# Two-layer decoder with state-space mixing, cross-attention and ternary feed-forward layers

A Trainium2 kernel in raw Bass, and a series of changes to it. Each change is traced through the code, then its result is given.

Each of the five engines runs its own program in one block, and every cross-engine order is a hand-written semaphore wait held in a `Signal`, whose `at(b, k)` turns a batch index and a step into a count. After a shared setup that loads most of the weights and makes the feed-forward matrices ternary, the kernel overlaps two phases: phase a does the first layer's selective scan for batch `b`, while phase r does attention, feed-forward and the second layer for batch `b - 1`. The phases are Python generators that `both` interleaves, two R steps after each A step, and `round_done` joins all engines between rounds. On VectorE, `Links` numbers the instructions whose results that same engine reads later, so that it waits on its own completions. Matmuls accumulate in the PSUM tensors `G`, `Y` and `R`, and SyncE moves inputs, scan rows and outputs by DMA.

## The inputs

The reference program's inputs, by name, type and shape:

~~~text
x: float32 [4, 512, 256]
ctx_1024: float32 [4, 64, 256]
mask_SxS2_bk0: bool [512, 64]
L0_attn_norm_w: float32 [256]
L0_attn_in_proj_w: float32 [1024, 256]
L0_attn_conv_w: float32 [512, 4]
L0_attn_conv_b: float32 [512]
L0_attn_x_proj_w: float32 [48, 512]
L0_attn_dt_proj_w: float32 [512, 16]
L0_attn_dt_proj_b: float32 [512]
L0_attn_A_log: float32 [512, 16]
L0_attn_Dp: float32 [512]
L0_attn_out_proj_w: float32 [256, 512]
L0_xattn_Wq: float32 [256, 256]
L0_xattn_Wk: float32 [256, 256]
L0_xattn_Wv: float32 [256, 256]
L0_xattn_Wo: float32 [256, 256]
L0_ffn_w_gate: float32 [1024, 256]
L0_ffn_w_up: float32 [1024, 256]
L0_ffn_w_down: float32 [256, 1024]
L1_attn_in_proj_w: float32 [768, 256]
L1_attn_conv_w: float32 [512, 1, 4]
L1_attn_conv_b: float32 [512]
L1_attn_x_proj_w: float32 [128, 512]
L1_attn_dt_proj_w: float32 [512, 512]
L1_attn_dt_proj_b: float32 [512]
L1_attn_A_log: float32 [512, 64]
L1_attn_D: float32 [512]
L1_attn_out_proj_w: float32 [256, 512]
L1_xattn_fm_w: float32 [16, 16]
L1_xattn_fm_b: float32 [16]
L1_xattn_fc_w: float32 [256, 512]
L1_xattn_fc_b: float32 [256]
L1_ffn_ln1_g: float32 [256]
L1_ffn_ln1_b: float32 [256]
L1_ffn_w1: float32 [1024, 256]
L1_ffn_b1: float32 [1024]
L1_ffn_ln2_g: float32 [1024]
L1_ffn_ln2_b: float32 [1024]
L1_ffn_w2: float32 [256, 1024]
L1_ffn_b2: float32 [256]
~~~

## The kernel

This version passes the check below. Parts that the changes do not touch are left out, as marked.

~~~python
import numpy as np
import concourse.bass as bass
from concourse import mybir
from contextlib import ExitStack
P = 128
B, S, D = 4, 512, 256
T = S // P
KD = D // P
E = 512
J = E // P
N = 16
R_DT = 16
DBL = R_DT + 2 * N
TAPS = 4
PAD = TAPS - 1
CTX = 64
HD = 16
HPB = P // HD
PAIRS = HPB // 2
VW = 2 * HD + 1
FF = 1024
KF = FF // P
HALF = FF // 2
NG = 8
SCAN_STEPS = (N // NG) * J * (NG // 2)
MAGIC = 12582912.0
LN2 = 0.6931471805599453
LP_LEAD = -0.008539197696065145
LP_ROOT = 2.485816
LP_PAIRS = ((0.94338271, 1.19595692 ** 2), (-0.41215137, 1.89275996 ** 2), (-1.86992382, 1.38354564 ** 2))
LP_GAIN = -LP_LEAD
class Signal:
    def __init__(self, sem, per):
        self.sem, self.per = sem, per
    def at(self, b, k=None):
        return b * self.per + (self.per if k is None else k)
class Links:
    def __init__(self, eng, steps, b):
        self.eng, self.steps, self.b, self.n = eng, steps, b, 0
    def mark(self, ins):
        ins.then_inc(self.steps.sem, 1)
        self.n += 1
        return self.n
    def wait(self, mark):
        self.eng.wait_ge(self.steps.sem, self.steps.at(self.b, mark))
    def link(self, ins):
        self.wait(self.mark(ins))
    def done(self, what):
        assert self.n == self.steps.per, (what, self.n, self.steps.per)
def decoder(nc, w, out, scratch):
    fp32, bf16, u8 = mybir.dt.float32, mybir.dt.bfloat16, mybir.dt.uint8
    ALU, ACT, AX = mybir.AluOpType, mybir.ActivationFunctionType, mybir.AxisListType
    es = ExitStack()
    with es:
        def sb(name, shape, dt=fp32):
            return es.enter_context(nc.sbuf_tensor(name, shape, dt))
        def signal(name, per=1):
            return Signal(es.enter_context(nc.semaphore(name)), per)
        ident = sb("ident", [P, P])
        ident_h = sb("ident_h", [P, P], bf16)
        head_of = sb("head_of", [P, HPB])
        pair_rows = sb("pair_rows", [HPB, PAIRS, P])
        eye_h = sb("eye_h", [CTX, HPB * CTX], bf16)
        ones = sb("ones", [P, P])
        neg_half = sb("neg_half", [P, T])
# ... lines 66 to 85 left out
        TERN = ("gate", "up", "down", "w1", "w2")
# ... lines 87 to 110 left out
        WORK = 8448
# ... lines 112 to 114 left out
        def part(at, n, dt=fp32, rows=P):
            v = work[0:rows, at:at + n]
            return v if dt is fp32 else v.bitcast(dt)
# ... lines 118 to 129 left out
        def oT(k):
            return oT_b[:, k, :] if k < KD else xrT[:, k - KD, :]
# ... lines 132 to 145 left out
        statt, mvt, rst = sb("statt", [P, 2, 6]), sb("mvt", [P, T, 2]), sb("rst", [P, 2, T])
        stage = [work[:, 0:2048], work[:, 2048:4096], work[:, 4096:6144],
                 u[:, :, :].rearrange("p j s -> p (j s)"), delta[:, :, :].rearrange("p j s -> p (j s)")]
        eye_stage = zs[0:CTX, 0, :]
        maskT_8 = zs[0:CTX, 1, :].bitcast(u8)[:, 0:S]
        mask_8 = zs[:, 2, :].bitcast(u8)[:, 0:T * CTX].rearrange("p (t c) -> p t c", t=T)
        def blocks_of(name):
            return w[name].rearrange("(k p) n -> p k n", p=P)
        LOAD_LIST = [(ident[:], w["ident"]), (head_of[:], w["head_of"]), (pair_rows[:], w["pair_rows"]), (eye_stage, w["eye"]),
                     (maskT_8, w["maskT"]), (mask_8, w["mask"].rearrange("(t p) c -> p t c", p=P)),
                     (w_x0[:], blocks_of("x0T")), (w_dt0[:], w["dt0T"]), (w_out0[:], blocks_of("out0T")),
                     (wq[:], blocks_of("WqT")), (wk[:], blocks_of("WkT")), (wv[:], blocks_of("WvT")), (wo[:], blocks_of("WoT")),
                     (w_in1[:], blocks_of("in1T")), (w_dt1[:], blocks_of("dt1T")), (w_out1[:], blocks_of("out1T")),
                     (w_fc[:], blocks_of("fcT")), (cols[:, 0:23], w["cols"][:, 0:23]), (cols[:, 24:56], w["cols"][:, 23:55]),
                     (bias_rows[0:1, :], w["bias_rows"][0:1, :]), (bias_rows[32:33, :], w["bias_rows"][1:2, :]),
                     (a_neg[:], blocks_of("A_log"))]
        LOAD_LIST += [(dst[:], w[n].partition_broadcast(P)) for dst, n in
                      ((ln1_g, "ln1_g"), (ln1_b, "ln1_b"), (b2, "b2"), (b1, "b1"), (ln2_g, "ln2_g"), (ln2_b, "ln2_b"))]
        LOADS = len(LOAD_LIST)
        G = es.enter_context(nc.psum_tensor("G", [P, 4, S], fp32))
        Y = es.enter_context(nc.psum_tensor("Y", [P, S], fp32))
        R = [es.enter_context(nc.psum_tensor(f"R{i}", [P, S], fp32)) for i in range(3)]
        ld_weights, ld_raw, ld_fm = (Signal(es.enter_context(nc.semaphore(n)), 16) for n in ("ld_weights", "ld_raw", "ld_fm"))
        fm_zero, set_link, w_sums, w_total, a_exp, set_done = (
            signal(n) for n in ("fm_zero", "set_link", "w_sums", "w_total", "a_exp", "set_done"))
        passed = signal("passed")
        round_done = signal("round_done", 5)
        a_v, a_a, a_g = signal("a_vector_link", 22), signal("a_scalar_link", 2), signal("a_gpsimd_link", 2)
        r_v, r_g = signal("r_vector_link", 142), signal("r_gpsimd_link", 15)
        ld_x, ld_win, ld_res, st_bc = signal("ld_x", 16), signal("ld_win", 16), signal("ld_res", 16), signal("st_bc", 16)
        ld_bc = [signal(f"ld_bc{i}", 16 * (N // NG)) for i in range(NG)]
        sq_ready, rms_ready, xs_ready, pads_zero = (signal(n) for n in ("sq_ready", "rms_ready", "xs_ready", "pads_zero"))
        xT_ps, xT_ready = signal("xT_ps", KD), signal("xT_ready", KD)
        in_ps, xi_ready, zth_ready, zs_ready = signal("in_ps", 2 * J), signal("xi_ready", J), signal("zth_ready", J), signal("zs_ready", J)
        conv_ready, xth_ready, xc_ready = signal("conv_ready", J), signal("xth_ready", J), signal("xc_ready", J)
        dbl_ps, dbl_ready, dt_ps, v_ready = signal("dbl_ps"), signal("dbl_ready"), signal("dt_ps", J), signal("v_ready", J)
        w_ready, lp_square, lp_used = signal("w_ready", 2), signal("lp_square", 6), signal("lp_used", 6)
        delta_ready, u_ready, skip_ready = signal("delta_ready", 2), signal("u_ready", 2), signal("skip_ready")
# ... lines 184 to 189 left out
        q_ps, q_ready, kv_ps, kf_ready = signal("q_ps", 2 * KD), signal("q_ready", 2 * KD), signal("kv_ps", 2), signal("kf_ready", 2)
        vbd_zero, vbd_ready, kbd_ready = signal("vbd_zero", 2), signal("vbd_ready", 2), signal("kbd_ready", 2 * KD)
        lg_ps, mx_ready, mt_ps, nmt_ready = signal("lg_ps", 16), signal("mx_ready", 16), signal("mt_ps", 4), signal("nmt_ready", 4)
        st_ps, pt_ready, av_ps, o_ready = (signal(n, 16) for n in ("st_ps", "pt_ready", "av_ps", "o_ready"))
        ot_ps, oT_ready, proj_ps, at_sum = signal("ot_ps", 6), signal("oT_ready", 6), signal("proj_ps", 8), signal("at_sum", 8)
        mv_ready, rs_ready, ln_ready = signal("mv_ready", 6), signal("rs_ready", 6), signal("ln_ready", 6)
        xq_ready, xqt_ps, xqT_ready = signal("xq_ready", 2), signal("xqt_ps", 2), signal("xqT_ready", 2)
        up_ps, gth_ready, up_used = signal("up_ps", 16), signal("gth_ready", 8), signal("up_used", 16)
        hq_ready, hqt_ps, hqT_ready, down_ps, ff_sum = (signal(n, 8) for n in ("hq_ready", "hqt_ps", "hqT_ready", "down_ps", "ff_sum"))
        gelu_ready, mvt_ready, rst_ready, hn_ready, hl_ready = (signal(n, T) for n in ("gelu_ready", "mvt_ready", "rst_ready", "hn_ready", "hl_ready"))
        xln_ready, xb_ready, pads1_zero = signal("xln_ready"), signal("xb_ready"), signal("pads1_zero")
        u_ps, ui_ready, uc_ready, v1_ps, th1_ready, y1_ready, out1_ps, m_sum = (
            signal(n, J) for n in ("u_ps", "ui_ready", "uc_ready", "v1_ps", "th1_ready", "y1_ready", "out1_ps", "m_sum"))
        V, A, G_, PE, SP = nc.vector, nc.scalar, nc.gpsimd, nc.tensor, nc.sync
        Gm = G
        def ts(t, n=P):
            return slice(t * n, (t + 1) * n)
        def tensor_setup(pe):
            pe.wait_ge(w_sums.sem, 1)
            PE.matmul(R[0][:, 0:5], ones[:], w_sum, start=True, stop=True).then_inc(w_total.sem, 1)
            pe.wait_ge(set_done.sem, 1)
        def tensor_a(pe, b):
            pe.wait_ge(xs_ready.sem, xs_ready.at(b))
            for k in range(KD):
                for t in range(T):
                    last = PE.transpose(Gm[:, k, ts(t)], xs[:, t, ts(k)], ident[:])
# ... lines 216 to 249 left out
        def tensor_states(pe, b, s):
            group, at = s // 4, s % 4
            pe.wait_ge(prod_ready.sem, prod_ready.at(b, s + 1))
            if at == 0 and group > 0:
                pe.wait_ge(y_taken.sem, y_taken.at(b, group))
            for i in range(2):
                last = PE.matmul(Y[:], ident[:], prod[:, s % 2, i, :], start=at == 0 and i == 0, stop=at == 3 and i == 1)
            last.then_inc(prod_used.sem, 1)
        def tensor_transpose(pe, b, use, src, ready):
            pe.wait_ge(ready.sem, ready.at(b, use[0]))
            for k in range(KD):
                for t in range(T):
                    last = PE.transpose(R[k][:, ts(t)], src[:, t, ts(k)], ident[:])
                last.then_inc(tr_ps.sem, 1)
        def tensor_attention(pe, b, n, src, ready, use):
            blocks, first_block, tr = (KD, 0, 0) if n == 0 else (2 * KD, KD, 2 * KD)
            F = n + 1
# ... lines 267 to 319 left out
                def scores(i):
                    if i >= 2:
                        pe.wait_ge(pt_ready.sem, pt_ready.at(b, g0 + i - 1))
                    bank = R[i % 2 * 2][:]
                    for f in range(F):
                        PE.matmul(bank, kbd[:, f, ts(i)], qf[:, f, m, :], start=f == 0, stop=False)
                    last = PE.matmul(bank, pair_rows[:, i, :], nmt, start=False, stop=n == 1)
                    if n == 0:
                        last = PE.matmul(bank, eye_h[:, 0:P], mbias[:], start=False, stop=True)
                    last.then_inc(st_ps.sem, 1)
# ... lines 330 to 431 left out
        def tensor_r(pe, b):
            yield from tensor_attention(pe, b, 0, x1, x1_ready, (1,))
            yield from tensor_ff(pe, b, 0)
            yield from tensor_mamba(pe, b)
            yield from tensor_attention(pe, b, 1, xcur, ln_ready, (3,))
            yield
            yield
            yield from tensor_ff(pe, b, 1)
        def scalar_setup(act):
            act.wait_ge(ld_weights.sem, LOADS * 16)
            A.activation(a_neg[:, :, :], a_neg[:, :, :], ACT.Exp).then_inc(a_exp.sem, 1)
            act.wait_ge(set_done.sem, 1)
        def scalar_a(act, b):
            act.wait_ge(ld_x.sem, ld_x.at(b))
# ... lines 446 to 507 left out
        def scalar_transpose(act, b, use):
            for k in range(KD):
                act.wait_ge(tr_ps.sem, tr_ps.at(b, KD * use + k + 1))
                A.activation(xrT[:, k, :], R[k][:], ACT.Copy).then_inc(tr_ready.sem, 1)
        def scalar_attention(act, b, n):
# ... lines 513 to 531 left out
            last.then_inc(kf_ready.sem, 1)
            act.wait_ge(vbd_zero.sem, vbd_zero.at(b, n + 1))
            vps = R[1][:, P:P + D].rearrange("p (g h e) -> p g h e", h=2, e=HD)
            for h in range(2):
# ... lines 536 to 604 left out
        def scalar_r(act, b):
            yield from scalar_attention(act, b, 0)
            yield from scalar_ff(act, b, 0)
            yield from scalar_mamba(act, b)
            yield from scalar_attention(act, b, 1)
            yield
            yield
            yield from scalar_ff(act, b, 1)
        def gpsimd_setup(pool):
            G_.memset(fm[:, :], 0.0).then_inc(fm_zero.sem, 1)
            pool.wait_ge(set_done.sem, 1)
        def inverse_root(pool, b, links, out_, var, tmp, n, ready):
            links.link(G_.tensor_tensor(tmp, var, eps[:, 0:n], ALU.add))
            G_.tensor_tensor(out_, tmp, neg_half[:, 0:n], ALU.pow).then_inc(ready.sem, 1)
# ... lines 619 to 652 left out
        def gate_y(pool, b, j):
            pool.wait_ge(y_taken.sem, y_taken.at(b, J + j + 1))
            G_.tensor_tensor(yacc[:, j, :], yacc[:, j, :], zs[:, j, :], ALU.mult).then_inc(y_gated.sem, 1)
        def gpsimd_norm(pool, b, links, use):
            pool.wait_ge(mv_ready.sem, mv_ready.at(b, use + 1))
            inverse_root(pool, b, links, rs_r[:, 1, :], mv_r[:, :, 1], rs_r[:, 0, :], T, rs_ready)
        def gpsimd_r(pool, b):
# ... lines 660 to 681 left out
            yield
            pool.wait_ge(ln_ready.sem, ln_ready.at(b, 5))
            links.link(G_.tensor_tensor(xln[:, :, :], xln[:, :, :], ln1_g[:, :].unsqueeze(1).to_broadcast([P, T, D]), ALU.mult))
            G_.tensor_tensor(xln[:, :, :], xln[:, :, :], ln1_b[:, :].unsqueeze(1).to_broadcast([P, T, D]), ALU.add).then_inc(xln_ready.sem, 1)
            G_.tensor_tensor(res[:, :, :], xcur[:, :, :], b2[:, :].unsqueeze(1).to_broadcast([P, T, D]), ALU.add).then_inc(xb_ready.sem, 1)
            yield
            yield
# ... lines 689 to 702 left out
        def vector_setup(dve):
            n = [0]
            def link(ins):
                n[0] += 1
                ins.then_inc(set_link.sem, 1)
                dve.wait_ge(set_link.sem, n[0])
            V.memset(ones[:], 1.0)
            V.memset(neg_half[:], -0.5)
            V.memset(eps[:], 1e-5)
            V.memset(decay[:], 0.9)
            for q, (a, _) in enumerate(LP_PAIRS):
                V.memset(lp_bias[:, q:q + 1], a * (LP_GAIN ** 0.5 if q == 0 else 1.0))
            dve.wait_ge(ld_weights.sem, LOADS * 16)
# ... lines 716 to 727 left out
            dve.wait_ge(ld_raw.sem, 5 * 16)
            for i, raw in enumerate(stage):
                last = V.tensor_reduce(w_sum[:, i:i + 1], raw, AX.X, ALU.add, apply_absolute_value=True)
            last.then_inc(w_sums.sem, 1)
            dve.wait_ge(w_total.sem, 1)
            link(V.tensor_scalar(w_mean, R[0][:, 0:5], 1.0 / (D * FF), 1e-5, ALU.mult, ALU.max))
            link(V.reciprocal(w_inv, w_mean))
            for i, raw in enumerate(stage):
                link(V.tensor_scalar(raw, raw, w_inv[:, i:i + 1], 1.0, ALU.mult, ALU.min))
                link(V.tensor_scalar(raw, raw, -1.0, MAGIC, ALU.max, ALU.add))
                last = V.tensor_scalar(tern[i][:], raw, MAGIC, None, ALU.subtract)
            link(last)
            V.memset(mx, 0.0).then_inc(set_done.sem, 1)
        def vector_norm_stats(dve, links, src, marks, stat, mv, ready):
            made = []
            for t in range(T):
                links.wait(marks[t])
                made.append(links.mark(V.bn_stats(stat[:, t, :], src[:, t, :])))
            links.wait(made[-1])
            dve.sem_inc(passed.sem, 1)
            for t in range(T):
                last = V.bn_aggr(mv[:, t, :], stat[:, t, :])
            last.then_inc(ready.sem, 1)
        def vector_norm_apply(dve, dst, src, mv, rs, ready):
            for t in range(T):
                last = V.tensor_scalar(dst[:, t, :], src[:, t, :], mv[:, t, 0:1], rs[:, 1, t:t + 1], ALU.subtract, ALU.mult)
            last.then_inc(ready.sem, 1)
        def vector_a(dve, b, with_r):
            links = Links(dve, a_v, b)
            V.memset(xi[:, :, 0:PAD], 0.0).then_inc(pads_zero.sem, 1)
            dve.wait_ge(pads_zero.sem, pads_zero.at(b))
            yield
            marks = [None] * J
            for tap in range(TAPS):
                for j in range(J):
                    weight, src = conv_w0[:, j * TAPS + tap:j * TAPS + tap + 1], xi[:, j, tap:tap + S]
                    if tap == 0:
                        dve.wait_ge(xi_ready.sem, xi_ready.at(b, j + 1))
                        ins = V.tensor_scalar(xc[:, j, :], src, weight, conv_b0[:, j:j + 1], ALU.mult, ALU.add)
                    else:
                        links.wait(marks[j])
                        ins = V.scalar_tensor_tensor(xc[:, j, :], src, weight, xc[:, j, :], ALU.mult, ALU.add)
                    if tap < TAPS - 1:
                        marks[j] = links.mark(ins)
                    else:
                        ins.then_inc(conv_ready.sem, 1)
            yield
            for j in range(J):
# ... lines 776 to 782 left out
            for h in range(2):
                half = slice(2 * h, 2 * h + 2)
                dve.wait_ge(w_ready.sem, w_ready.at(b, h + 1))
                links.link(V.scalar_tensor_tensor(delta[:, half, :], yacc[:, half, :], -LP_ROOT, yacc[:, half, :], ALU.add, ALU.mult))
                for q, (_, c) in enumerate(LP_PAIRS):
                    n = 3 * h + q
                    dve.wait_ge(lp_square.sem, lp_square.at(b, n + 1))
# ... lines 790 to 815 left out
            for t in range(T):
                dve.wait_ge(out0_ps.sem, out0_ps.at(b, t + 1))
                marks.append(links.mark(V.scalar_tensor_tensor(x1[:, t, :], xres[:, t, :], 2.0, Gm[:, t, 0:D], ALU.mult, ALU.add)))
            vector_norm_stats(dve, links, x1, marks, stat_a, mv_a, mv_a_ready)
            yield
# ... lines 821 to 824 left out
        def times_c(dve, b, s):
            slot = s % 4 * 2
            dve.wait_ge(h_ready.sem, h_ready.at(b, s + 1))
            if s == 0:
                dve.wait_ge(skip_ready.sem, skip_ready.at(b))
                dve.wait_ge(u_ready.sem, u_ready.at(b))
            if s >= 2:
                dve.wait_ge(prod_used.sem, prod_used.at(b, s - 1))
            V.tensor_tensor(prod[:, s % 2, :, :], Gm[:, s % 2 * 2:s % 2 * 2 + 2, :], bc[:, slot:slot + 2, 1, :], ALU.mult).then_inc(prod_ready.sem, 1)
        def take_y(dve, b, group):
            j = group % J
            dve.wait_ge(prod_used.sem, prod_used.at(b, 4 * group + 4))
            if group >= J:
                dve.wait_ge(y_taken.sem, y_taken.at(b, group - J + 1))
            V.tensor_tensor(yacc[:, j, :], yacc[:, j, :], Y[:], ALU.add).then_inc(y_taken.sem, 1)
        def vector_attention(dve, b, n, src, links, use):
            F, W = n + 1, HD * (n + 1)
            yield
            yield
            for h in range(2):
                own, other = vbd[CTX * h:CTX * h + CTX, :, h, :], vbd[CTX * h:CTX * h + CTX, :, 1 - h, :]
                V.memset(other, 0.0)
                if n == 0:
                    V.memset(own[:, :, HD:2 * HD], 0.0)
                last = V.memset(own[:, :, 2 * HD:], 1.0)
            last.then_inc(vbd_zero.sem, 1)
            for m in range(KD):
                if m == 0:
                    dve.wait_ge(kf_ready.sem, kf_ready.at(b, n + 1))
                else:
                    dve.wait_ge(st_ps.sem, st_ps.at(b, 8 * n + 4))
                for f in range(F):
                    last = V.tensor_tensor(kbd[:, f, :].rearrange("p (h c) -> p h c", c=CTX),
                                           kf[:, f, m:m + 1, :].to_broadcast([P, HPB, CTX]),
                                           head_of[:, :].unsqueeze(2).to_broadcast([P, HPB, CTX]), ALU.mult)
                last.then_inc(kbd_ready.sem, 1)
                if m == 0:
                    yield
                for t in range(T):
                    g = 8 * n + 4 * m + t
                    dve.wait_ge(lg_ps.sem, lg_ps.at(b, g + 1))
                    V.tensor_reduce(mx[:, t, :], R[t % 2 * 2][:].rearrange("p (h c) -> p h c", c=CTX), AX.X, ALU.max, negate=True).then_inc(mx_ready.sem, 1)
                yield
                yield
                for i in range(PAIRS):
                    g = 8 * n + 4 * m + i
                    dve.wait_ge(av_ps.sem, av_ps.at(b, g + 1))
                    av = R[1][:, 0:T * 2 * VW].rearrange("p (t h e) -> p t h e", t=T, h=2)
                    links.link(V.reciprocal(rden[:, g % 2, :, :], av[:, :, :, 2 * HD]))
                    if n == 0:
                        links.link(V.tensor_tensor(rden[:, g % 2, :, :], rden[:, g % 2, :, :], any_key[:, :].unsqueeze(2).to_broadcast([P, T, 2]), ALU.mult))
                    if (n == 0 and m == 1 and i == 0) or (n == 1 and i % 2 == 0 and (m, i) != (0, 0)):
                        dve.wait_ge(ot_ps.sem, ot_ps.at(b, 1 if n == 0 else KD + 2 * m + i // 2))
                    at = 2 * W * (i if n == 0 else i % 2)
                    V.tensor_tensor(o[:, :, at:at + 2 * W].rearrange("p t (h e) -> p t h e", h=2), av[:, :, :, 0:W],
                                    rden[:, g % 2, :, :].unsqueeze(3).to_broadcast([P, T, 2, W]), ALU.mult).then_inc(o_ready.sem, 1)
                    yield
            for t in range(T):
                dve.wait_ge(proj_ps.sem, proj_ps.at(b, T * n + t + 1))
                V.tensor_tensor(res[:, t, :], src[:, t, :], R[t % 2 * 2][:, 0:D], ALU.add).then_inc(at_sum.sem, 1)
            dve.wait_ge(at_sum.sem, at_sum.at(b, T * n + T))
            norm_stats_r(dve, b, links, res, use)
            yield
            dve.wait_ge(rs_ready.sem, rs_ready.at(b, use + 1))
            vector_norm_apply(dve, xcur, res, mv_r, rs_r, ln_ready)
            yield
        def norm_stats_r(dve, b, links, src, use):
            made = [links.mark(V.bn_stats(stat_r[:, t, :], src[:, t, :])) for t in range(T)]
            links.wait(made[-1])
            dve.sem_inc(passed.sem, 1)
            for t in range(T):
                last = V.bn_aggr(mv_r[:, t, :], stat_r[:, t, :])
            last.then_inc(mv_ready.sem, 1)
        def vector_mamba(dve, b, links):
            V.memset(up[:, :, 0:PAD], 0.0).then_inc(pads1_zero.sem, 1)
            yield
            dve.wait_ge(pads1_zero.sem, pads1_zero.at(b))
            for pair in range(J // 2):
                marks = {}
                for tap in range(TAPS):
                    for j in (2 * pair, 2 * pair + 1):
                        weight, src = conv_w1[:, j * TAPS + tap:j * TAPS + tap + 1], up[:, j % 2, tap:tap + S]
                        if tap == 0:
                            dve.wait_ge(ui_ready.sem, ui_ready.at(b, j + 1))
                            ins = V.tensor_scalar(uc[:, j, :], src, weight, conv_b1[:, j:j + 1], ALU.mult, ALU.add)
                        else:
                            links.wait(marks[j])
                            ins = V.scalar_tensor_tensor(uc[:, j, :], src, weight, uc[:, j, :], ALU.mult, ALU.add)
                        if tap < TAPS - 1:
                            marks[j] = links.mark(ins)
                        else:
                            ins.then_inc(uc_ready.sem, 1)
                yield
            for j in range(J):
                dve.wait_ge(th1_ready.sem, th1_ready.at(b, j + 1))
                links.link(V.scalar_tensor_tensor(gy[:, j, :], th1[:, j % 2, :], 3.0, uc[:, j, :], ALU.add, ALU.mult))
                V.tensor_tensor_scan(gy[:, j, :], decay[:].to_broadcast([P, S]), gy[:, j, :], 0.0, ALU.mult, ALU.add).then_inc(y1_ready.sem, 1)
            yield
            for t in range(T):
                dve.wait_ge(out1_ps.sem, out1_ps.at(b, t + 1))
                V.tensor_tensor(res[:, t, :], xcur[:, t, :], R[t % 2][:, 0:D], ALU.add).then_inc(m_sum.sem, 1)
            dve.wait_ge(m_sum.sem, m_sum.at(b))
            norm_stats_r(dve, b, links, res, 2)
            yield
            dve.wait_ge(rs_ready.sem, rs_ready.at(b, 3))
            vector_norm_apply(dve, xcur, res, mv_r, rs_r, ln_ready)
            yield
        def quant_scale(links, s, cols_, src, axis_t):
            c = cols_
            links.link(V.tensor_reduce(s[:, 0, c], src, AX.X, ALU.max, apply_absolute_value=True))
            links.link(V.tensor_scalar(s[:, 1, c], s[:, 0, c], 1e-5, None, ALU.max))
            links.link(V.reciprocal(s[:, 2, c], s[:, 1, c]))
            return links.mark(V.tensor_scalar(s[:, 3, c], s[:, 2, c], 127.0, None, ALU.mult))
        def vector_ff(dve, b, n, links):
            src = xcur if n == 0 else xln
            if n == 1:
                dve.wait_ge(xln_ready.sem, xln_ready.at(b))
            else:
                dve.wait_ge(ln_ready.sem, ln_ready.at(b, 1))
            ready = quant_scale(links, sc, slice(0, T), src[:, :, :], True)
            if n == 0:
                a = links.mark(V.tensor_scalar(sc[:, 4, :], sc[:, 1, :], w_mean[:, 0:1], 0.5 / 127, ALU.mult, ALU.mult))
                links.link(V.tensor_scalar(sc[:, 5, :], sc[:, 1, :], w_mean[:, 1:2], 1.0 / 127, ALU.mult, ALU.mult))
                links.link(V.tensor_tensor(sc[:, 5, :], sc[:, 5, :], sc[:, 4, :], ALU.mult))
            else:
                links.link(V.tensor_scalar(sc[:, 4, :], sc[:, 1, :], w_mean[:, 3:4], 1.0 / 127, ALU.mult, ALU.mult))
            links.wait(ready)
            for t in range(T):
                last = V.tensor_scalar(xw[:, t, :], src[:, t, :], sc[:, 3, t:t + 1], MAGIC, ALU.mult, ALU.add)
            links.link(last)
            V.tensor_scalar(xq[:, :, :], xw[:, :, :], MAGIC, None, ALU.subtract).then_inc(xq_ready.sem, 1)
            yield
            for t in range(T + 1):
                r = t % 2
                if t < T:
# ... lines 960 to 963 left out
                            dve.wait_ge(gth_ready.sem, gth_ready.at(b, 2 * t + h + 1))
                            links.link(V.scalar_tensor_tensor(hb, hb, 1.0, R[0][:], ALU.add, ALU.mult))
                            V.scalar_tensor_tensor(hb, R[1][:], sc[:, 5, t:t + 1], hb, ALU.mult, ALU.mult).then_inc(up_used.sem, 1)
                        else:
                            dve.wait_ge(up_ps.sem, up_ps.at(b, step + 1))
                            V.scalar_tensor_tensor(hb, R[h][:], sc[:, 4, t:t + 1], b1[:, ts(h, HALF)], ALU.mult, ALU.add).then_inc(up_used.sem, 1)
                    if n == 0:
                        dve.wait_ge(up_used.sem, up_used.at(b, 2 * t + 2))
                    else:
                        dve.wait_ge(gelu_ready.sem, gelu_ready.at(b, t + 1))
                        for h in range(2):
                            links.link(V.bn_stats(statt[:, h, :], hbuf[:, r, ts(h, HALF)]))
                        dve.sem_inc(passed.sem, 1)
                        V.bn_aggr(mvt[:, t, :], statt[:, :, :].rearrange("p h c -> p (h c)")).then_inc(mvt_ready.sem, 1)
                        dve.wait_ge(rst_ready.sem, rst_ready.at(b, t + 1))
                        V.tensor_scalar(hbuf[:, r, :], hbuf[:, r, :], mvt[:, t, 0:1], rst[:, 1, t:t + 1], ALU.subtract, ALU.mult).then_inc(hn_ready.sem, 1)
                        dve.wait_ge(hl_ready.sem, hl_ready.at(b, t + 1))
                    links.wait(quant_scale(links, sh, slice(t, t + 1), hbuf[:, r, :], False))
                    links.mark(V.tensor_scalar(sh[:, 4, t:t + 1], sh[:, 1, t:t + 1], w_mean[:, 2 + 2 * n:3 + 2 * n], 1.0 / 127, ALU.mult, ALU.mult))
                    links.link(V.tensor_scalar(hbuf[:, r, :], hbuf[:, r, :], sh[:, 3, t:t + 1], MAGIC, ALU.mult, ALU.add))
                    if T * n + t >= 2:
                        dve.wait_ge(hqt_ps.sem, hqt_ps.at(b, T * n + t - 1))
                    V.tensor_scalar(hq[:, r, :], hbuf[:, r, :], MAGIC, None, ALU.subtract).then_inc(hq_ready.sem, 1)
                yield
                yield
                if t > 0:
                    d = t - 1
                    dve.wait_ge(down_ps.sem, down_ps.at(b, T * n + d + 1))
                    if n == 1 and d == 0:
                        dve.wait_ge(xb_ready.sem, xb_ready.at(b))
                    V.scalar_tensor_tensor(res[:, d, :], R[2][:, 0:D], sh[:, 4, d:d + 1], (xcur if n == 0 else res)[:, d, :],
                                           ALU.mult, ALU.add).then_inc(ff_sum.sem, 1)
                yield
# ... lines 997 to 1000 left out
            dve.wait_ge(rs_ready.sem, rs_ready.at(b, use + 1))
            vector_norm_apply(dve, xcur, res, mv_r, rs_r, ln_ready)
            yield
        def vector_r(dve, b):
# ... lines 1005 to 1008 left out
            yield from vector_mamba(dve, b, links)
            yield from vector_attention(dve, b, 1, xcur, links, 3)
            dve.wait_ge(ln_ready.sem, ln_ready.at(b, 4))
            norm_stats_r(dve, b, links, xcur, 4)
            yield
            dve.wait_ge(rs_ready.sem, rs_ready.at(b, 5))
# ... lines 1015 to 1018 left out
        def sync_setup(sp):
            for dst, src in LOAD_LIST:
                sp.dma_start(dst, src).then_inc(ld_weights.sem, 16)
            for raw, name in zip(stage, TERN):
                sp.dma_start(raw.rearrange("p (k f) -> p k f", k=w[name].shape[0] // P), w[name].rearrange("(k p) f -> p k f", p=P)).then_inc(ld_raw.sem, 16)
            sp.wait_ge(fm_zero.sem, 1)
            for h in range(HPB):
                sp.dma_start(fm[HD * h:HD * h + HD, HD * h:HD * h + HD], w["fm_wT"]).then_inc(ld_fm.sem, 16)
            sp.wait_ge(ld_fm.sem, HPB * 16)
            sp.wait_ge(set_done.sem, 1)
        def tokens(dram, b):
            return dram[bass.ds(b, 1), :, :].rearrange("b (t p) d -> p (b t) d", p=P)
        def sync_a(sp, b):
            sp.dma_start(xin, tokens(w["x"], b)).then_inc(ld_x.sem, 16)
# ... lines 1033 to 1049 left out
                if s < SCAN_STEPS:
                    yield
            sp.wait_ge(da_ready.sem, da_ready.at(b))
            sp.wait_ge(dbu_ready.sem, dbu_ready.at(b))
            sp.dma_start(xres, tokens(w["x"], b)).then_inc(ld_res.sem, 16)
            yield
            yield
        def load_bc(sp, n):
            sp.dma_start(bc[:, n % NG, :, :], scratch[:, n, :].partition_broadcast(P)).then_inc(ld_bc[n % NG].sem, 16)
        def sync_r(sp, b):
            for k in range(2):
                sp.dma_start(ctxT[:, :, ts(k, CTX)], w["ctxT"][bass.ds(b, 1), :, :].rearrange("b (k p) c -> p (b k) c", p=P)).then_inc(ld_ctx.sem, 16)
            for _ in range(R_STEPS - 1):
                yield
            sp.wait_ge(ln_ready.sem, ln_ready.at(b, 6))
            sp.dma_start(tokens(out, b), xcur[:, :, :]).then_inc(st_out.sem, 16)
            sp.wait_ge(st_out.sem, st_out.at(b))
            sp.sem_inc(passed.sem, 1)
            yield
        ATT = 3 + 2 * (2 + PAIRS) + 2
        FFS = 1 + 3 * (T + 1) + 2
        R_STEPS = ATT + FFS + 6 + ATT + 2 + FFS
        A_STEPS = 5 + SCAN_STEPS + 2
        def both(a, r):
            done = 0
            for s in range(A_STEPS):
                next(a)
                while done < (s + 1) * R_STEPS // A_STEPS:
                    next(r)
                    done += 1
            assert next(a, None) is None and next(r, None) is None
        def alone(steps, n):
            k = sum(1 for _ in steps)
            assert k == n, (k, n)
        def run(eng, phase_a, phase_r):
            def close():
                eng.drain().then_inc(round_done.sem, 1)
            alone(phase_a(eng, 0, False), A_STEPS)
            close()
            with eng.Fori(1, B) as b:
                eng.wait_ge(round_done.sem, round_done.at(b, 0))
                both(phase_a(eng, b, True), phase_r(eng, b - 1))
                close()
            eng.wait_ge(round_done.sem, 5 * B)
            alone(phase_r(eng, B - 1), R_STEPS)
        block = es.enter_context(nc.Block())
        @block.sync
        def _(sp):
            sync_setup(sp)
            run(sp, lambda e, b, r: sync_a(e, b), sync_r)
        @block.gpsimd
        def _(pool):
            gpsimd_setup(pool)
            run(pool, lambda e, b, r: gpsimd_a(e, b), gpsimd_r)
        @block.scalar
        def _(act):
            scalar_setup(act)
            run(act, lambda e, b, r: scalar_a(e, b), scalar_r)
        @block.vector
        def _(dve):
            vector_setup(dve)
            run(dve, vector_a, vector_r)
        @block.tensor
        def _(pe):
            tensor_setup(pe)
            run(pe, lambda e, b, r: tensor_a(e, b), tensor_r)
def constants():
    head_of = (np.arange(P)[:, None] // HD == np.arange(HPB)[None, :]).astype(np.float32)
    pair_rows = np.zeros((HPB, PAIRS, P), np.float32)
    for i in range(PAIRS):
        pair_rows[2 * i, i, :CTX] = 1
        pair_rows[2 * i + 1, i, CTX:] = 1
    return {"ident": np.eye(P, dtype=np.float32), "head_of": head_of, "pair_rows": pair_rows,
            "eye": np.tile(np.eye(CTX, dtype=np.float32), (1, HPB))}
def lay_out(v):
    def column(x):
        return x.reshape(-1, P).T
    def taps(x):
        return x.reshape(J, P, TAPS).transpose(1, 0, 2).reshape(P, J * TAPS)
    return {
        "x": v["x"], "ctxT": v["ctx_1024"].transpose(0, 2, 1), "mask": v["mask_SxS2_bk0"],
        "maskT": v["mask_SxS2_bk0"].T,
        "in0T": v["L0_attn_in_proj_w"].T, "x0T": v["L0_attn_x_proj_w"].T, "dt0T": v["L0_attn_dt_proj_w"].T,
        "out0T": v["L0_attn_out_proj_w"].T, "A_log": v["L0_attn_A_log"],
        "WqT": v["L0_xattn_Wq"].T, "WkT": v["L0_xattn_Wk"].T, "WvT": v["L0_xattn_Wv"].T, "WoT": v["L0_xattn_Wo"].T,
        "gate": v["L0_ffn_w_gate"].T, "up": v["L0_ffn_w_up"].T, "down": v["L0_ffn_w_down"].T,
        "in1T": v["L1_attn_in_proj_w"].T, "dt1T": v["L1_attn_dt_proj_w"].T, "out1T": v["L1_attn_out_proj_w"].T,
        "fm_wT": v["L1_xattn_fm_w"].T, "fcT": v["L1_xattn_fc_w"].T, "w1": v["L1_ffn_w1"].T, "w2": v["L1_ffn_w2"].T,
        "ln1_g": v["L1_ffn_ln1_g"], "ln1_b": v["L1_ffn_ln1_b"], "b1": v["L1_ffn_b1"],
        "ln2_g": v["L1_ffn_ln2_g"], "ln2_b": v["L1_ffn_ln2_b"], "b2": v["L1_ffn_b2"],
        "bias_rows": np.stack([np.tile(v["L1_xattn_fm_b"], D // HD), v["L1_xattn_fc_b"]]),
        "cols": np.concatenate([
            column(v["L0_attn_norm_w"]), column(v["L0_attn_conv_b"]), column(v["L0_attn_dt_proj_b"]), column(v["L0_attn_Dp"]),
            column(v["L1_attn_conv_b"]), column(v["L1_attn_dt_proj_b"]), column(np.tile(v["L1_xattn_fm_b"], HPB)),
            taps(v["L0_attn_conv_w"]), taps(v["L1_attn_conv_w"].reshape(E, TAPS))], axis=1),
    }
def kernel(**inputs):
    import concourse.bacc as bacc
    from concourse.bass_utils import run_bass_kernel_spmd
    nc = bacc.Bacc("TRN2", target_bir_lowering=False, num_devices=1)
    arrays, w = {}, {}
    for name, a in {**lay_out({k: np.asarray(a) for k, a in inputs.items()}), **constants()}.items():
        arrays[name + "_in"] = a = np.ascontiguousarray(a)
        w[name] = nc.dram_tensor(name + "_in", a.shape, mybir.dt.from_np(a.dtype), kind="ExternalInput").ap()
    out = nc.dram_tensor("out", (B, S, D), mybir.dt.float32, kind="ExternalOutput").ap()
    scratch = nc.dram_tensor("bc_rows", (2, N, S), mybir.dt.float32, kind="Internal").ap()
    decoder(nc, w, out, scratch)
    return run_bass_kernel_spmd(nc, [arrays], core_ids=[0]).results[0]["out"]
~~~

## The check

Each version is built for the chip and then run in the instruction-level simulator with its race detector on. The run must end, and the outputs must be finite and agree with the reference within bounds. A version can fail by a data race (a PSUM bank conflict among them), a semaphore race, a deadlock, NaN or inf, wrong values, a read of memory that it has not written, or a refusal by the build. The simulator fills memory that was never written with NaN and refuses most reads of bytes that still belong to an earlier tile.

## Change 1, to the kernel above

~~~diff
--- before.py
+++ after.py
@@ -35,18 +35,18 @@
     def at(self, b, k=None):
         return b * self.per + (self.per if k is None else k)
 class Links:
-    def __init__(self, eng, steps, b):
-        self.eng, self.steps, self.b, self.n = eng, steps, b, 0
+    def __init__(self, eng, signal, b):
+        self.eng, self.signal, self.b, self.n = eng, signal, b, 0
     def mark(self, ins):
-        ins.then_inc(self.steps.sem, 1)
+        ins.then_inc(self.signal.sem, 1)
         self.n += 1
         return self.n
     def wait(self, mark):
-        self.eng.wait_ge(self.steps.sem, self.steps.at(self.b, mark))
+        self.eng.wait_ge(self.signal.sem, self.signal.at(self.b, mark))
     def link(self, ins):
         self.wait(self.mark(ins))
     def done(self, what):
-        assert self.n == self.steps.per, (what, self.n, self.steps.per)
+        assert self.n == self.signal.per, (what, self.n, self.signal.per)
 def decoder(nc, w, out, scratch):
     fp32, bf16, u8 = mybir.dt.float32, mybir.dt.bfloat16, mybir.dt.uint8
     ALU, ACT, AX = mybir.AluOpType, mybir.ActivationFunctionType, mybir.AxisListType
@@ -168,7 +168,6 @@
         ld_weights, ld_raw, ld_fm = (Signal(es.enter_context(nc.semaphore(n)), 16) for n in ("ld_weights", "ld_raw", "ld_fm"))
         fm_zero, set_link, w_sums, w_total, a_exp, set_done = (
             signal(n) for n in ("fm_zero", "set_link", "w_sums", "w_total", "a_exp", "set_done"))
-        passed = signal("passed")
         round_done = signal("round_done", 5)
         a_v, a_a, a_g = signal("a_vector_link", 22), signal("a_scalar_link", 2), signal("a_gpsimd_link", 2)
         r_v, r_g = signal("r_vector_link", 142), signal("r_gpsimd_link", 15)
@@ -743,9 +742,9 @@
             for t in range(T):
                 links.wait(marks[t])
                 made.append(links.mark(V.bn_stats(stat[:, t, :], src[:, t, :])))
-            links.wait(made[-1])
-            dve.sem_inc(passed.sem, 1)
-            for t in range(T):
+            for t in range(T):
+                links.wait(made[t])
+                dve.wait_ge(set_done.sem, 1)
                 last = V.bn_aggr(mv[:, t, :], stat[:, t, :])
             last.then_inc(ready.sem, 1)
         def vector_norm_apply(dve, dst, src, mv, rs, ready):
@@ -890,9 +889,9 @@
             yield
         def norm_stats_r(dve, b, links, src, use):
             made = [links.mark(V.bn_stats(stat_r[:, t, :], src[:, t, :])) for t in range(T)]
-            links.wait(made[-1])
-            dve.sem_inc(passed.sem, 1)
-            for t in range(T):
+            for t in range(T):
+                links.wait(made[t])
+                dve.wait_ge(set_done.sem, 1)
                 last = V.bn_aggr(mv_r[:, t, :], stat_r[:, t, :])
             last.then_inc(mv_ready.sem, 1)
         def vector_mamba(dve, b, links):
@@ -973,7 +972,6 @@
                         dve.wait_ge(gelu_ready.sem, gelu_ready.at(b, t + 1))
                         for h in range(2):
                             links.link(V.bn_stats(statt[:, h, :], hbuf[:, r, ts(h, HALF)]))
-                        dve.sem_inc(passed.sem, 1)
                         V.bn_aggr(mvt[:, t, :], statt[:, :, :].rearrange("p h c -> p (h c)")).then_inc(mvt_ready.sem, 1)
                         dve.wait_ge(rst_ready.sem, rst_ready.at(b, t + 1))
                         V.tensor_scalar(hbuf[:, r, :], hbuf[:, r, :], mvt[:, t, 0:1], rst[:, 1, t:t + 1], ALU.subtract, ALU.mult).then_inc(hn_ready.sem, 1)
@@ -1064,7 +1062,7 @@
             sp.wait_ge(ln_ready.sem, ln_ready.at(b, 6))
             sp.dma_start(tokens(out, b), xcur[:, :, :]).then_inc(st_out.sem, 16)
             sp.wait_ge(st_out.sem, st_out.at(b))
-            sp.sem_inc(passed.sem, 1)
+            sp.wait_ge(set_done.sem, 1)
             yield
         ATT = 3 + 2 * (2 + PAIRS) + 2
         FFS = 1 + 3 * (T + 1) + 2
@@ -1127,8 +1125,8 @@
     def taps(x):
         return x.reshape(J, P, TAPS).transpose(1, 0, 2).reshape(P, J * TAPS)
     return {
-        "x": v["x"], "ctxT": v["ctx_1024"].transpose(0, 2, 1), "mask": v["mask_SxS2_bk0"],
-        "maskT": v["mask_SxS2_bk0"].T,
+        "x": v["x"], "ctxT": v["ctx_1024"].transpose(0, 2, 1), "mask": v["mask_SxS2_bk0"].view(np.uint8),
+        "maskT": v["mask_SxS2_bk0"].T.copy().view(np.uint8),
         "in0T": v["L0_attn_in_proj_w"].T, "x0T": v["L0_attn_x_proj_w"].T, "dt0T": v["L0_attn_dt_proj_w"].T,
         "out0T": v["L0_attn_out_proj_w"].T, "A_log": v["L0_attn_A_log"],
         "WqT": v["L0_xattn_Wq"].T, "WkT": v["L0_xattn_Wk"].T, "WvT": v["L0_xattn_Wv"].T, "WoT": v["L0_xattn_Wo"].T,
~~~

The change removes `passed`, has each `bn_aggr` in `vector_norm_stats` and `norm_stats_r` wait on its own `bn_stats` mark and on `set_done`, renames a `Links` field, and passes the masks as uint8 views. Two things are to be checked: whether every `bn_aggr`, including the one reading `statt`, is ordered after the `bn_stats` it consumes, and whether the byte views match what `mask_8` and `maskT_8` expect.

`norm_stats_r` issues four `bn_stats`, each raising the link semaphore by one and giving `made[0]` to `made[3]`. `links.wait(made[t])` stands before the `bn_aggr` that reads `stat_r[:, t, :]`. Increments fire on completion and VectorE is a strict FIFO, so that count proves the matching `bn_stats` done. `vector_norm_stats` has the same wait for `stat`. For `statt`, `links.link` marks and waits after each of the two halves, so both are complete before its `bn_aggr`. `set_done` reached 1 with the last memset of `vector_setup`, so waits for 1 pass. Each `bn_aggr` is ordered.

`LOAD_LIST` moves `w["mask"]` into the u8 view `mask_8` with `sp.dma_start`. The Trainium skill's page "DMA: Bandwidth & Descriptors" allows a cast only from GpSimd, so the mask already has one byte per element. `.view(np.uint8)` therefore keeps its shape: `T * CTX` is 256 bytes per partition for `mask_8`, and `.T.copy()` gives 64 rows of `S` = 512 bytes for `maskT_8`. Shapes and bytes agree.

Verdict: it passes the check.

Result: the version passed the check.

## Change 2, on top of change 1

~~~diff
--- before.py
+++ after.py
@@ -744,7 +744,6 @@
                 made.append(links.mark(V.bn_stats(stat[:, t, :], src[:, t, :])))
             for t in range(T):
                 links.wait(made[t])
-                dve.wait_ge(set_done.sem, 1)
                 last = V.bn_aggr(mv[:, t, :], stat[:, t, :])
             last.then_inc(ready.sem, 1)
         def vector_norm_apply(dve, dst, src, mv, rs, ready):
@@ -891,7 +890,6 @@
             made = [links.mark(V.bn_stats(stat_r[:, t, :], src[:, t, :])) for t in range(T)]
             for t in range(T):
                 links.wait(made[t])
-                dve.wait_ge(set_done.sem, 1)
                 last = V.bn_aggr(mv_r[:, t, :], stat_r[:, t, :])
             last.then_inc(mv_ready.sem, 1)
         def vector_mamba(dve, b, links):
@@ -938,8 +936,6 @@
             src = xcur if n == 0 else xln
             if n == 1:
                 dve.wait_ge(xln_ready.sem, xln_ready.at(b))
-            else:
-                dve.wait_ge(ln_ready.sem, ln_ready.at(b, 1))
             ready = quant_scale(links, sc, slice(0, T), src[:, :, :], True)
             if n == 0:
                 a = links.mark(V.tensor_scalar(sc[:, 4, :], sc[:, 1, :], w_mean[:, 0:1], 0.5 / 127, ALU.mult, ALU.mult))
@@ -1062,7 +1058,6 @@
             sp.wait_ge(ln_ready.sem, ln_ready.at(b, 6))
             sp.dma_start(tokens(out, b), xcur[:, :, :]).then_inc(st_out.sem, 16)
             sp.wait_ge(st_out.sem, st_out.at(b))
-            sp.wait_ge(set_done.sem, 1)
             yield
         ATT = 3 + 2 * (2 + PAIRS) + 2
         FFS = 1 + 3 * (T + 1) + 2
~~~

The change removes the `set_done` waits before the norm `bn_aggr` calls and after the output store, and the `ln_ready` wait in `vector_ff` for `n == 0`. Two things are to be checked: whether `quant_scale` reads `xcur` only after `vector_norm_apply`'s writes have completed, and whether `links.wait(made[t])` alone orders each `bn_aggr` after its `bn_stats`.

`vector_attention` ends with a wait on `rs_ready`, then `vector_norm_apply(dve, xcur, res, mv_r, rs_r, ln_ready)`: four `tensor_scalar` writes, one per `xcur[:, t, :]`, the last raising `ln_ready`. `ATT` is 17, and 78 `R_STEPS` over 39 `A_STEPS` puts R steps 17 and 18 behind one A step, so `vector_ff` follows at once on the same queue. For `n == 0`, `src` is `xcur`, and `quant_scale` opens with `links.link(V.tensor_reduce(s[:, 0, c], src, AX.X, ALU.max, apply_absolute_value=True))`. That link waits after the reduce. The newest wait in front of it is `rs_ready`, ahead of all four writes. The Trainium skill's page "VectorE: DVE Perf Modes" states that the drain between ops does not make a same-engine read-after-write safe. The reduce and the writes to `xcur` are a data race.

`links.wait(made[t])` still stands directly before the `bn_aggr` in both norm helpers and covers the `bn_stats` that wrote its slice. `set_done` was already 1 from setup, so its removed waits ordered nothing there. This place holds, but the read of `xcur` does not.

Verdict: it fails with a data race.

Result: the version failed with a data race.

~~~text
RaceCondition: Single-core race (core 0)
READ(xcur) without proper synchronization with prior op WRITE(xcur) which is DVE instruction #295, but this READ is only synchronized with DVE instructions through #291.
Prior Instruction I-2364 : DVE TensorScalarPtr wait:S[rs_ready]>=R[DVE_tmp_2263] out=[dt.float32@xcur_set:[[1024, 128], [1, 256]]] in=[dt.float32@work_set:[[8448, 128], [1, 256]], dt.float32@mv_r_set:[[8, 128], [1, 1]], dt.float32@rs_r_set+4:[[8, 128], [1, 1]]] op0=AluOpType.subtract reverse0=False op1=AluOpType.mult reverse1=False apply_transpose=False is_tensor_scalar_addr=False is_scalar_tensor_tensor=False is_tensor_tensor_scan=False negate_second_output=False 
[cut]
~~~

## Change 3, to the kernel above

~~~diff
--- before.py
+++ after.py
@@ -841,13 +841,8 @@
             F, W = n + 1, HD * (n + 1)
             yield
             yield
-            for h in range(2):
-                own, other = vbd[CTX * h:CTX * h + CTX, :, h, :], vbd[CTX * h:CTX * h + CTX, :, 1 - h, :]
-                V.memset(other, 0.0)
-                if n == 0:
-                    V.memset(own[:, :, HD:2 * HD], 0.0)
-                last = V.memset(own[:, :, 2 * HD:], 1.0)
-            last.then_inc(vbd_zero.sem, 1)
+            V.memset(vbd[:, :, :, 0:2 * HD], 0.0)
+            V.memset(vbd[:, :, :, 2 * HD], 1.0).then_inc(vbd_zero.sem, 1)
             for m in range(KD):
                 if m == 0:
                     dve.wait_ge(kf_ready.sem, kf_ready.at(b, n + 1))
@@ -890,9 +885,9 @@
             yield
         def norm_stats_r(dve, b, links, src, use):
             made = [links.mark(V.bn_stats(stat_r[:, t, :], src[:, t, :])) for t in range(T)]
-            links.wait(made[-1])
-            dve.sem_inc(passed.sem, 1)
-            for t in range(T):
+            for t in range(T):
+                links.wait(made[t])
+                dve.wait_ge(set_done.sem, 1)
                 last = V.bn_aggr(mv_r[:, t, :], stat_r[:, t, :])
             last.then_inc(mv_ready.sem, 1)
         def vector_mamba(dve, b, links):
~~~

The change fills all of `vbd` with two memsets instead of per-head ones, and makes `norm_stats_r` wait per `bn_stats` mark and on `set_done` instead of incrementing `passed`. Two things are to be checked: whether `vbd`'s column `2 * HD` gives each head a denominator over its own keys only, and whether each `bn_aggr` in `norm_stats_r` follows the completed `bn_stats` it reads.

`constants` sets `pair_rows[2 * i, i, :CTX] = 1` and `pair_rows[2 * i + 1, i, CTX:] = 1`, so a pair's scores put one head's keys on rows 0 to 63 and the other's on rows 64 to 127. The replaced memsets gave `vbd` the same blocks: ones in column `2 * HD` of `own`, and zero in all of `other`. Now `V.memset(vbd[:, :, :, 2 * HD], 1.0)` puts ones in all 128 rows for both heads. The product with `vbd` sums over partitions, so `av[:, :, :, 2 * HD]` becomes d0 + d1 for each head instead of d0 or d1. The value columns keep zeros for the partner, so head 0's weights sum to d0 / (d0 + d1), below one. The heads shrink by different factors before the projection is added to `src`, so both attentions give wrong values.

In `norm_stats_r`, `links.wait(made[t])` precedes the `bn_aggr` that reads `stat_r[:, t, :]`, and the mark fires when that `bn_stats` completes. `set_done` has stood at 1 since setup, so its wait passes. This place is ordered; the denominators alone are wrong.

Verdict: it gives wrong values.

Result: the version gave wrong values.

~~~text
output 0 (4, 512, 256): relative error 3.911e-01 (under 2e-2 is asked for); farthest at (0, 111, 242): -1.1702402830123901 for 1.7444729804992676
~~~

## Change 4, on top of change 1

~~~diff
--- before.py
+++ after.py
@@ -938,8 +938,6 @@
             src = xcur if n == 0 else xln
             if n == 1:
                 dve.wait_ge(xln_ready.sem, xln_ready.at(b))
-            else:
-                dve.wait_ge(ln_ready.sem, ln_ready.at(b, 1))
             ready = quant_scale(links, sc, slice(0, T), src[:, :, :], True)
             if n == 0:
                 a = links.mark(V.tensor_scalar(sc[:, 4, :], sc[:, 1, :], w_mean[:, 0:1], 0.5 / 127, ALU.mult, ALU.mult))
@@ -972,6 +970,7 @@
                         dve.wait_ge(gelu_ready.sem, gelu_ready.at(b, t + 1))
                         for h in range(2):
                             links.link(V.bn_stats(statt[:, h, :], hbuf[:, r, ts(h, HALF)]))
+                        dve.wait_ge(set_done.sem, 1)
                         V.bn_aggr(mvt[:, t, :], statt[:, :, :].rearrange("p h c -> p (h c)")).then_inc(mvt_ready.sem, 1)
                         dve.wait_ge(rst_ready.sem, rst_ready.at(b, t + 1))
                         V.tensor_scalar(hbuf[:, r, :], hbuf[:, r, :], mvt[:, t, 0:1], rst[:, 1, t:t + 1], ALU.subtract, ALU.mult).then_inc(hn_ready.sem, 1)
~~~

The change removes the `ln_ready` wait at the start of `vector_ff` for `n == 0` and adds a `set_done` wait before the `bn_aggr` that reads `statt`. Two things are to be checked: whether the first `tensor_reduce` in `quant_scale` reads `xcur` only after `vector_norm_apply`'s writes have completed, and whether that `bn_aggr` stays ordered after both `bn_stats` writes to `statt`.

The version it starts from has `dve.wait_ge(ln_ready.sem, ln_ready.at(b, 1))` between two uses of `xcur` on VectorE. Before it, `vector_norm_apply` issues four `tensor_scalar` instructions that write `xcur`, and `ln_ready` rises when the last completes. After it, `quant_scale` starts with a `tensor_reduce` over `src[:, :, :]`, which for `n == 0` is all 4 x 256 columns of `xcur`. With the wait gone, the newest wait ahead of the reduce is `rs_ready`, which precedes the writes; the reduce's own `links.link` waits only behind it. `both` runs two R steps per A step, so R steps 17 and 18 are adjacent and no phase a code falls between. Queue order starts the reduce later, but the Trainium skill's page "VectorE: DVE Perf Modes" says that the drain between ops does not make a same-engine read-after-write safe. The read of `xcur` races with its writes.

For `statt`, `links.link` waits after each of the two `bn_stats`, so both halves are complete before `bn_aggr`. The added wait asks for `set_done` at 1, the count setup left. That place holds, and the earlier read decides.

Verdict: it fails with a data race.

Result: the version failed with a data race.

~~~text
RaceCondition: Single-core race (core 0)
READ(xcur) without proper synchronization with prior op WRITE(xcur) which is DVE instruction #295, but this READ is only synchronized with DVE instructions through #291.
Prior Instruction I-2374 : DVE TensorScalarPtr wait:S[rs_ready]>=R[DVE_tmp_2269] out=[dt.float32@xcur_set:[[1024, 128], [1, 256]]] in=[dt.float32@work_set:[[8448, 128], [1, 256]], dt.float32@mv_r_set:[[8, 128], [1, 1]], dt.float32@rs_r_set+4:[[8, 128], [1, 1]]] op0=AluOpType.subtract reverse0=False op1=AluOpType.mult reverse1=False apply_transpose=False is_tensor_scalar_addr=False is_scalar_tensor_tensor=False is_tensor_tensor_scan=False negate_second_output=False 
[cut]
~~~
